# A change to a kernel

A Trainium2 kernel in raw Bass. Each change is traced through the code before it is run; then its result is given, and at the end why.

## The inputs

From the reference program:

~~~python
kernel_name = 'mk_xattn_ffn_d1_seqx_r4_475a6a'
~~~

The reference program's inputs, by name, type and shape:

~~~text
x: float32 [2, 512, 512]
ctx_2048: float32 [2, 1024, 512]
L0_xattn_q_w: float32 [512, 512]
L0_xattn_q_b: float32 [512]
L0_xattn_k_w: float32 [512, 512]
L0_xattn_k_b: float32 [512]
L0_xattn_v_w: float32 [512, 512]
L0_xattn_v_b: float32 [512]
L0_xattn_k_img_w: float32 [512, 512]
L0_xattn_k_img_b: float32 [512]
L0_xattn_v_img_w: float32 [512, 512]
L0_xattn_v_img_b: float32 [512]
L0_xattn_o_w: float32 [512, 512]
L0_xattn_o_b: float32 [512]
L0_xattn_norm_q_w: float32 [512]
L0_xattn_norm_k_w: float32 [512]
L0_xattn_norm_k_img_w: float32 [512]
L0_ffn_in_gamma: float32 [512]
L0_ffn_in_beta: float32 [512]
L0_ffn_agg_w: float32 [512, 512]
L0_ffn_agg_b: float32 [512]
L0_ffn_pn_gamma: float32 [512]
L0_ffn_pn_beta: float32 [512]
L0_ffn_d1_w: float32 [512, 2048]
L0_ffn_d1_b: float32 [2048]
L0_ffn_d2_w: float32 [2048, 512]
L0_ffn_d2_b: float32 [512]
L0_ffn_bc_w: float32 [512, 512]
L0_ffn_bc_b: float32 [512]
L0_ffn_gate_w: float32 [512, 512]
L0_ffn_gate_b: float32 [512]
L0_ffn_out_gamma: float32 [512]
L0_ffn_out_beta: float32 [512]
~~~

## The kernel

This version passes the check below. Parts that the changes do not touch are left out, as marked.

~~~python
from contextlib import ExitStack
import numpy as np
import concourse.bass as bass
from concourse import mybir
F32 = mybir.dt.float32
F32R = mybir.dt.float32r
ALU = mybir.AluOpType
ACT = mybir.ActivationFunctionType
AX = mybir.AxisListType
P = 128
D = 512
KC = D // P
NB = 2
TOK = 512
KEYS = 1024
IMG = 257
IMG_CHUNK = IMG // P
NH = 16
HD = D // NH
HPG = P // HD
NG = NH // HPG
QH = TOK // 2
NU = 2 * NB * NG
CH = KEYS // P
PAIRS = 6
NP = 2
XS = 6
F_EVERY = 3
LEAD = 4
HID = 2048
K_STEPS = 4
CHUNKS = 1
EPS_LN = 1e-5
EPS = 1e-6
SCALE = 1.0 / float(np.sqrt(np.float32(HD)))
COLS = ['L0_xattn_q_b', 'L0_xattn_k_b', 'L0_xattn_k_img_b', 'L0_xattn_norm_q_w', 'L0_xattn_norm_k_w',
        'L0_xattn_norm_k_img_w', 'L0_xattn_v_b', 'L0_xattn_v_img_b', 'L0_ffn_in_gamma', 'L0_ffn_in_beta',
        'L0_ffn_pn_gamma', 'L0_ffn_pn_beta']
QB, KB, KIB, NQ, NK, NKI, VB, VIB, ING, INB, PNG, PNB = range(len(COLS))
ROWS = ['L0_xattn_o_b', 'L0_ffn_gate_b', 'L0_ffn_out_gamma', 'L0_ffn_out_beta']
R_O, R_GATE, R_OG, R_OB = range(4)
def make_plan():
    plan = []
    add = lambda *e: plan.append(e)
    def proj(tile):
        kind = TILES[tile]
        for oc in range(KC):
            for piece in range(2 if kind[0] == 'k' and kind[2] == 0 else 1):
                add('proj', tile, oc, piece)
    def v(b, chunks):
        for c in chunks:
            add('v', b, c)
            if c == IMG_CHUNK:
                add('vimg', b)
            add('vstore', b, c)
# ... lines 56 to 102 left out
    ahead = 8 + LEAD
    extra = {}
    def at(step, *e):
        extra.setdefault(step, []).append(e)
    def closed(s):
        while any((s + n + ahead) % 8 == 1 for n in range(1, KC // CHUNKS)):
            s += 1
        return s
# ... lines 111 to 122 left out
        at(s + 1, 'ch_turn', 1 + k)
        s = closed(s + 2)
        for kc in range(KC):
            at(s + kc // CHUNKS, 'ch_d1', k, kc)
        s += KC // CHUNKS
        at(s, 'ch_gelu', k)
        at(s + 1, 'ch_hT', k)
        s = closed(s + 2)
        for m in range(KC):
            at(s + m // CHUNKS, 'ch_d2', k, m)
        s += KC // CHUNKS
        at(s, 'ch_sum', k)
        if k < K_STEPS - 1:
            at(s, 'ch_stat', 3 + k)
        s += 1
    at(s, 'ch_turn', 1 + K_STEPS)
    at(s + 1, 'ch_bc')
    at(s + 2, 'ch_spread', 0)
    at(s + 2, 'ch_spread', 1)
    s += 3
    at(s, 'res2')
    for f in range(8):
        if f >= 6:
            s = max(s, 8 * NU)
        while (s + 4 + ahead) % 8 == 1 and s + 4 < 8 * NU:
            s += 1
        at(s, 'f_stat', f)
        at(s + 1, 'f_norm', f)
        at(s + 2, 'f_turn', f)
        at(s + 3, 'f_gate', f, 0)
        at(s + 4, 'f_gate', f, 1)
        at(s + 5, 'f_exp', f)
        at(s + 6, 'f_sig', f)
        at(s + 8, 'f_stat2', f)
        at(s + 9, 'f_out', f)
        s += F_EVERY
    cut = {s for s, es in extra.items() for e in es if e[0] in ('ch_d1', 'ch_d2', 'f_gate') and e[2] > 0
           and not any(x[:2] == e[:2] and x[2] == 0 for x in es)}
    for k in range(4):
        s = 8 * NG * (k + 1) + (1 if k < 3 else 0)
        for n in range(2):
            while s in cut:
                s += 1
            extra.setdefault(s, []).insert(n if k == 3 else 0, ('o', k, n))
            s += 1 if k < 3 else 0
    for t in range(ahead):
        add('S1', t)
    last = max(max(extra), 8 * NU)
    for r in range(last + 1):
        if r < 8 * NU:
            add('S2', r)
            if r % 8 == 0 and r > 0 and r // 8 + 2 < NU:
                add('load', r // 8 + 2)
            if r % 8 == 1 and r // 8 + 1 < NU and r > 8:
                add('load_v', r // 8 + 1)
        if 1 <= r <= 8 * NU:
            add('PV', r - 1)
            if r % 8 == 0:
                add('attn', r // 8 - 1)
        t = r + ahead
        if t % 8 == 1 and t // 8 <= NU:
            add('shift', t // 8 - 1)
        if r < 12:
            add('late', r)
        for e in extra.get(r, []):
            plan.append(e)
        if t < 8 * NU:
            add('S1', t)
        if t % 8 == 0 and t <= 8 * NU:
            add('logs', t // 8 - 1)
    first = [i for i, e in enumerate(plan) if e == ('S1', 8)][0]
    plan.insert(first + 1, ('logs', 0))
    first = [i for i, e in enumerate(plan) if e == ('S1', 9)][0]
    plan.insert(first + 1, ('shift', 0))
    return plan
TILES = [('q', 1), ('q', 0), ('k', 0, 0), ('k', 0, 1), ('k', 1, 0), ('k', 1, 1)]
SPLITS = ['wq', 'wki', 'wk', 'c00', 'c01', 'wvi', 'wv', 'c10', 'c11']
JOBS = {'xT': 'dve', 'proj': 'act', 'sumsq': 'act', 'v': 'act', 'vimg': 'act', 'shift': 'dve', 'o': 'dve',
        'ch_turn': 'dve', 'ch_agg': 'dve', 'ch_d1': 'dve', 'ch_hT': 'dve', 'ch_d2': 'dve', 'ch_sum': 'dve',
        'ch_bc': 'dve', 'ch_spread': 'dve', 'f_turn': 'act', 'f_gate': 'dve'}
PV_BANK = 6
SHARED_BANK = 7
def build(nc, T, out):
    plan = make_plan()
    jobs = [e for e in plan if e[0] in JOBS and not (e[0] in ('ch_d1', 'ch_d2') and e[2] < KC - 1)
            and not (e[0] == 'f_gate' and e[2] == 0)]
    for n, e in enumerate(plan):
        if e[0] in ('ch_d1', 'ch_d2', 'f_gate') and e[2] == 0:
            end = plan.index((e[0], e[1], 1 if e[0] == 'f_gate' else KC - 1))
            within = [x for x in plan[n:end] if x[0] in JOBS and x[:2] != e[:2]]
            assert not within, within
    job_at = {e: n for n, e in enumerate(jobs)}
    n_first = next(n for n, e in enumerate(jobs) if e[0] == 'shift')
    bank_of = [n % 8 if n < n_first else SHARED_BANK for n in range(len(jobs))]
    def emptied(n):
        eng = JOBS[jobs[n][0]]
        return eng, sum(JOBS[e[0]] == eng for e in jobs[:n + 1])
    def before_in_bank(bank, n):
        return max((m for m in range(n) if bank_of[m] == bank), default=None)
    def pieces(tile):
        kind = TILES[tile]
        if kind[0] == 'q':
            return [('wq', 0, 512, 0, 512, QB, None)]
        if kind[2] == 1:
            return [('wk', 0, 512, 0, 512, KB, NK)]
        return [('wki', 0, IMG + 1, 0, IMG, KIB, NKI), ('wk', IMG - 1, 512, IMG, 512, KB, NK)]
    def unit(u):
        k = u // NG
        return 1 - k // NB, k % NB, u % NG
    def pair_slot(u, j):
        n = 2 * u + j // 2
        return n % PAIRS, j % 2, n // PAIRS
    ctx = ExitStack()
    with ctx:
        base = (nc.sbuf_base + 63) // 64 * 64
        KB_ = 1024
        def sb(name, shape, dt, off):
            return nc.alloc_sbuf_tensor_at(name, shape, dt, offset=base + int(off))
        kst = sb("kst", [P, PAIRS, 2, KEYS], F32R, 0)
        qst = sb("qst", [P, PAIRS, 2, QH], F32R, 48 * KB_)
        o = 60 * KB_
        colp = sb("colp", [P, len(COLS), KC], F32, o); o += 256
        rows = sb("rows", [P, 4, D], F32, o); o += 8 * KB_
        chrow = sb("chrow", [P, D], F32, o); o += 2 * KB_
        d1b = sb("d1b", [P, D], F32, o)
# ... lines 248 to 301 left out
        xTt = sb("xTt", [P, 2, KC, P], F32, arena + 8 * KB_)
        zt = sb("zt", [P, 3, D], F32, arena + 12 * KB_)
        attT = sb("attT", [P, NG, QH], F32, rest + 17 * KB_)
        bcb1 = sb("bcb1", [P, D], F32, rest + 21 * KB_)
        x2s = sb("x2s", [P, XS, D], F32, rest + 23 * KB_)
        def residual(f):
            return x2s[:, f, :] if f < XS else x2e[:, f - XS, :]
        psum = ctx.enter_context(nc.psum_tensor("psum", [P, 8, 512], F32))
        score1 = psum[:, 0:4, :].rearrange("p (a b) n -> p a (b n)", a=2)
        score2 = psum[:, 4:6, :].rearrange("p b n -> p (b n)")
        kscr = nc.dram_tensor("kscr", (2, NB, D, KEYS), F32).ap()
        qscr = nc.dram_tensor("qscr", (2, 2, D, NB * QH), F32).ap()
        vscr = nc.dram_tensor("vscr", (NB, CH, P, D), F32).ap()
        def sem(name):
            return ctx.enter_context(nc.semaphore(name))
# ... lines 317 to 326 left out
        job_done = sem("job_done")
        emptied_by = {'act': sem("emptied_by_act"), 'dve': sem("emptied_by_dve")}
# ... lines 329 to 336 left out
        max_done = sem("max_done")
        exp1_done = sem("exp1_done")
        ln_done = sem("ln_done")
        negc_done = sem("negc_done")
        shift_loaded = [sem(f"shift_loaded{i}") for i in range(2)]
        s2_done = sem("s2_done")
        exp2_done = sem("exp2_done")
        pv_done = sem("pv_done")
        attn_done = sem("attn_done")
        act_order = sem("act_order")
        dve_order = sem("dve_order")
        pool_order = sem("pool_order")
        qw_ready = sem("qw_ready")
        ones_ready = sem("ones_ready")
        res_loaded = sem("res_loaded")
        res_ready = sem("res_ready")
        late_loaded = {n: sem("loaded_" + n) for n in ('wo', 'wg', 'agg', 'd1', 'd2', 'bc')}
        chx_zero = sem("chx_zero")
        row_loaded = sem("row_loaded")
        ch_stats = sem("ch_stats")
        ch_rstd = sem("ch_rstd")
        ch_norm = sem("ch_norm")
        gelu_in = sem("gelu_in")
        gelu_done = sem("gelu_done")
        tb_ready = sem("tb_ready")
        f_stats = sem("f_stats")
        f_rstd = sem("f_rstd")
        x2n_done = sem("x2n_done")
        z_ready = sem("z_ready")
        z_exp = sem("z_exp")
        z_clamped = sem("z_clamped")
        gate_done = sem("gate_done")
        mix_done = sem("mix_done")
        x2b_ready = sem("x2b_ready")
        out_ready = sem("out_ready")
        out_stored = sem("out_stored")
        pieces_before = [sum(len(pieces(t)) for t in range(n)) * KC for n in range(7)]
        f_stat_count = {e: n + 1 for n, e in enumerate(e for e in plan if e[0] in ('f_stat', 'f_stat2'))}
        def stores_of(tiles):
            return 16 * (4 * tiles // 2)
        n_const = 4 + 3 + 4 + 2
        i_split = {n: i for i, n in enumerate(SPLITS)}
        tok_of = {('k', 0, 0): 'c00', ('k', 0, 1): 'c01', ('k', 1, 0): 'c10', ('k', 1, 1): 'c11'}
        def last_job(test):
            return max(n for n, e in enumerate(jobs) if test(e))
        split_after = {
            'c00': last_job(lambda e: e[0] == 'proj' and e[1] == 0),
            'c01': last_job(lambda e: e[0] == 'proj' and e[1] == 1),
            'wvi': last_job(lambda e: e[0] == 'proj' and e[1] == 1),
            'c10': last_job(lambda e: e[0] in ('v', 'vimg') and e[1] == 0 and (e[0] == 'vimg' or e[2] < 4)),
            'c11': last_job(lambda e: e[0] == 'v' and e[1] == 0),
        }
        last_k = last_job(lambda e: e[0] == 'proj')
        last_v = last_job(lambda e: e[0] == 'v')
        block = ctx.enter_context(nc.Block())
        @block.sync
        def _(sp):
            x_t = T['x'].rearrange("b (q p) d -> p b q d", p=P)
            def load_raw(i):
                name = SPLITS[i]
                if name[0] == 'w':
                    src = T[name].rearrange("(k p) n -> p k n", p=P)
                else:
                    c0 = int(name[1]) * KEYS + int(name[2]) * 512
                    src = T['ctxT'].rearrange("(k p) n -> p k n", p=P)[:, :, c0:c0 + 512]
                sp.dma_start(raw[:, i % 2], src).then_inc(raw_loaded[i % 2], 16)
# ... lines 403 to 409 left out
            def split(i):
                if i + 2 < len(SPLITS):
                    sp.wait_ge(lo_done, i + 1)
                    load_raw(i + 2)
            def norm(tile):
                kind = TILES[tile]
                for oc in range(KC):
                    n = KC * tile + oc
                    if kind[0] == 'q':
                        dst = qscr[:, kind[1], oc * P:(oc + 1) * P, :]
                    else:
                        dst = kscr[:, kind[1], oc * P:(oc + 1) * P, 512 * kind[2]:512 * kind[2] + 512]
                    sp.wait_ge(norm_done, n + 1)
                    sp.dma_start(dst.rearrange("s p n -> p s n"), hl[:, n % 2].bitcast(F32)).then_inc(hl_stored[n % 2], 16)
            def vstore(b, c):
                i = CH * b + c
                n = job_at[('vimg', b)] if c == IMG_CHUNK else job_at[('v', b, c)]
                sp.wait_ge(emptied_by['act'], emptied(n)[1])
                sp.dma_start(vscr[b, c], vbuf[:, i % 2, :]).then_inc(v_stored[i % 2], 16)
            def load(u):
                h, b, g = unit(u)
                if u == 0:
# ... lines 432 to 435 left out
                    sp.wait_ge(job_done, job_at[('xT', 0, 3)] + 1)
                    sp.wait_ge(lo_done, len(SPLITS))
                if u == 2:
                    for s in range(2):
# ... lines 440 to 455 left out
            def load_v(u):
                h, b, g = unit(u)
                if u == 0:
                    for s in range(2):
                        sp.wait_ge(v_stored[s], 16 * CH)
                    sp.wait_ge(job_done, last_k + 1)
                if u >= 2:
                    sp.wait_ge(pv_done, 8 * (u - 1))
                sp.dma_start(vring[:, u % 2], vscr[b, :, :, P * g:P * (g + 1)].rearrange("c p n -> p c n")).then_inc(v_loaded[u % 2], 16)
            def shift(u):
                sp.wait_ge(emptied_by['dve'], emptied(job_at[('shift', u)])[1])
                slot = pair_slot(u, 0)[0]
                for part in range(2):
                    row = 96 + 2 * part
                    sp.dma_start(qst[row:row + 2, slot:slot + 2].rearrange("s a b n -> s (a b) n").bitcast(F32),
                                 crow[:, part, :].bitcast(F32)).then_inc(shift_loaded[u % 2], 16)
            def ch_row():
                sp.wait_ge(emptied_by['dve'], emptied(job_at[('o', 1, 1)])[1])
                sp.wait_ge(chx_zero, 1)
                for b in range(NB):
                    sp.dma_start(chx[b:b + 1, :], x2s[P - 1:P, 2 * b + 1, :]).then_inc(row_loaded, 16)
            def f_out(f):
                h, b, _ = unit(NG * (f // 2))
                sp.wait_ge(out_ready, f + 1)
                sp.dma_start(out.rearrange("b (q p) d -> b q p d", p=P)[b, 2 * h + f % 2], residual(f))\
                  .then_inc(out_stored, 16)
            steps = {'split': split, 'norm': norm, 'vstore': vstore, 'load': load, 'load_v': load_v, 'shift': shift,
                     'ch_row': ch_row, 'f_out': f_out}
            for e in plan:
                if e[0] in steps:
                    steps[e[0]](*e[1:])
            sp.wait_ge(out_stored, 16 * 8)
        @block.tensor
        def _(pe):
            def open_bank(n):
                m = before_in_bank(bank_of[n], n)
                if m is not None:
                    eng, count = emptied(m)
                    pe.wait_ge(emptied_by[eng], count)
                return psum[:, bank_of[n], :]
            def xT(h, n):
                job = job_at[('xT', h, n)]
                ps = open_bank(job)
                if job == 0:
                    pe.wait_ge(const_loaded, 16 * n_const)
                pe.wait_ge(xn_done, 4 * (1 - h) + n + 1)
                for kc in range(KC):
                    mm = pe.transpose(ps[:, kc * P:(kc + 1) * P], xin[:, 4 * h + n, kc * P:(kc + 1) * P], ident[:, :])
                mm.then_inc(job_done, 1)
            def three_passes(ps, left, right):
                for kc in range(KC):
                    for a, b in ((0, 0), (0, 1), (1, 0)):
                        mm = pe.matmul(ps, left(a, kc), right(b, kc), start=(kc == 0 and a + b == 0), stop=(kc == KC - 1 and a == 1))
                return mm
            def proj(tile, oc, piece):
                kind = TILES[tile]
                w, c0, c1 = pieces(tile)[piece][:3]
                job = job_at[('proj', tile, oc, piece)]
                ps = open_bank(job)
                if oc == 0 and piece == 0:
                    if kind[0] == 'q':
                        pe.wait_ge(emptied_by['dve'], emptied(job_at[('xT', kind[1], 3)])[1])
                        pe.wait_ge(lo_done, i_split['wq'] + 1)
                    else:
                        pe.wait_ge(lo_done, max(i_split[tok_of[kind]], i_split['wk']) + 1)
                x = token_parts[1 - kind[1] if kind[0] == 'q' else kind[2]]
                wt = w_parts[w]
                three_passes(ps[:, 0:c1 - c0], lambda a, kc: wt[:, a, kc, oc * P:(oc + 1) * P],
                             lambda a, kc: x[:, a, kc, c0:c1]).then_inc(job_done, 1)
            def sumsq(tile):
                ps = open_bank(job_at[('sumsq', tile)])
                if tile == 0:
                    pe.wait_ge(ones_ready, 1)
                pe.wait_ge(sumsq_added, tile + 1)
                pe.matmul(ps, inv_d[:, :].to_broadcast([P, P]), ssum[:, :], start=True, stop=True).then_inc(job_done, 1)
            def v_job(job, b, c, w):
                ps = open_bank(job)
                pe.wait_ge(lo_done, i_split[w] + 1)
                pe.wait_ge(lo_done, i_split[f"c{b}{c // 4}"] + 1)
                x = token_parts[c // 4]
                wt = w_parts[w]
                t0 = (c % 4) * P
                three_passes(ps, lambda a, kc: x[:, a, kc, t0:t0 + P], lambda a, kc: wt[:, a, kc, :]).then_inc(job_done, 1)
            def v(b, c):
                v_job(job_at[('v', b, c)], b, c, 'wvi' if c < IMG_CHUNK else 'wv')
            def vimg(b):
                v_job(job_at[('vimg', b)], b, IMG_CHUNK, 'wvi')
            def bank_before_attention(bank):
                eng, count = emptied(before_in_bank(bank, n_first))
                pe.wait_ge(emptied_by[eng], count)
            def S1(t):
                u, s = t // 8, t % 8
                j, qt = s // 2, s % 2
# ... lines 549 to 554 left out
                else:
                    pe.wait_ge(exp1_done, t - 1)
                for half in range(2):
                    mm = pe.matmul(score1[:, t % 2, half * 512:(half + 1) * 512], qst[0:96, slot, jj, qt * P:(qt + 1) * P],
# ... lines 559 to 575 left out
            def PV(r):
# ... lines 577 to 584 left out
                for j in range(HPG):
                    mm = pe.matmul(psum[32 * j:32 * j + 32, PV_BANK, 0:QH], vring[:, u % 2, c, 32 * j:32 * j + 32],
                                   prob[:, r % NP, j * QH:(j + 1) * QH], start=(c == 0), stop=(c == 7))
                mm.then_inc(pv_done, 1)
            def shift(u):
                ps = open_bank(job_at[('shift', u)])
                pe.wait_ge(negc_done, u + 1)
                for qt in range(2):
                    mm = pe.transpose(ps[0:8, qt * P:(qt + 1) * P], negc[:, u % 2, qt * 8:qt * 8 + 8], ident[:, :])
                mm.then_inc(job_done, 1)
            def o(k, n):
                ps = open_bank(job_at[('o', k, n)])
                pe.wait_ge(attn_done, NG * (k + 1))
                if k == 0:
                    pe.wait_ge(late_loaded['wo'], 16)
                for g in range(NG):
                    mm = pe.matmul(ps, attT[:, g, n * P:(n + 1) * P], wo[:, g, :], start=(g == 0), stop=(g == NG - 1))
                mm.then_inc(job_done, 1)
            def ch_turn(i):
                ps = open_bank(job_at[('ch_turn', i)])
                src = chx
                if i == 1 + K_STEPS:
                    pe.wait_ge(emptied_by['dve'], emptied(job_at[('ch_sum', K_STEPS - 1)])[1])
                    src = th
                else:
                    pe.wait_ge(ch_norm, i + 2)
                for kc in range(KC):
                    mm = pe.transpose(ps[:, kc * 32:(kc + 1) * 32], src[:, kc * P:(kc + 1) * P], ident[0:32, 0:32])
                mm.then_inc(job_done, 1)
            def thin(ps, w):
                for kc in range(KC):
                    mm = pe.matmul(ps[0:32, :], tT[:, kc, :], w[:, kc, :], start=(kc == 0), stop=(kc == KC - 1))
                mm.then_inc(job_done, 1)
            def ch_agg():
                ps = open_bank(job_at[('ch_agg',)])
                pe.wait_ge(late_loaded['agg'], 16)
                thin(ps, aggbc)
            def ch_d1(k, kc):
                ps = psum[:, SHARED_BANK, :]
                if kc == 0:
                    open_bank(job_at[('ch_d1', k, KC - 1)])
                    if k == 0:
                        pe.wait_ge(late_loaded['d1'], 64)
                for j in range(4):
                    mm = pe.matmul(ps[32 * j:32 * j + 32, :], tT[:, kc, :], d1[:, kc, 512 * j:512 * (j + 1)],
                                   start=(kc == 0), stop=(kc == KC - 1))
                if kc == KC - 1:
                    mm.then_inc(job_done, 1)
            def ch_hT(k):
                ps = open_bank(job_at[('ch_hT', k)])
                pe.wait_ge(gelu_done, k + 1)
                for m in range(4):
                    mm = pe.transpose(ps[:, m * P:(m + 1) * P], hb[:, m * P:(m + 1) * P], ident[:, :])
                mm.then_inc(job_done, 1)
            def ch_d2(k, j):
                ps = psum[:, SHARED_BANK, :]
                if j == 0:
                    open_bank(job_at[('ch_d2', k, KC - 1)])
                    if k == 0:
                        pe.wait_ge(late_loaded['d2'], 64)
                for m in range(4):
                    mm = pe.matmul(ps[32 * m:32 * m + 32, :], hT[:, m, 32 * j:32 * j + 32], d2[:, 4 * j + m, :],
                                   start=(j == 0), stop=(j == 3))
                if j == KC - 1:
                    mm.then_inc(job_done, 1)
            def ch_sum(k):
                ps = open_bank(job_at[('ch_sum', k)])
                pe.matmul(ps[0:32, :], sel[:, :], hb[:, :], start=True, stop=True).then_inc(job_done, 1)
            def ch_bc():
                ps = open_bank(job_at[('ch_bc',)])
                pe.wait_ge(late_loaded['bc'], 16)
                thin(ps, aggbc)
            def ch_spread(b):
                ps = open_bank(job_at[('ch_spread', b)])
                pe.wait_ge(emptied_by['dve'], emptied(job_at[('ch_bc',)])[1])
                pe.matmul(ps, ident[0:32, b:b + 1].to_broadcast([32, P]), chx[:, :], start=True, stop=True).then_inc(job_done, 1)
            def f_turn(f):
                ps = open_bank(job_at[('f_turn', f)])
                pe.wait_ge(x2n_done, f + 1)
                for kc in range(KC):
                    mm = pe.transpose(ps[:, kc * P:(kc + 1) * P], x2n[:, f % 2, kc * P:(kc + 1) * P], ident[:, :])
                mm.then_inc(job_done, 1)
            def f_gate(f, half):
                ps = psum[:, SHARED_BANK, :]
                if half == 0:
                    open_bank(job_at[('f_gate', f, 1)])
                    if f == 0:
                        pe.wait_ge(late_loaded['wg'], 16)
                for kc in (2 * half, 2 * half + 1):
                    mm = pe.matmul(ps, xTt[:, f % 2, kc, :], wg[:, kc, :], start=(kc == 0), stop=(kc == KC - 1))
                if half == 1:
                    mm.then_inc(job_done, 1)
            steps = {'xT': xT, 'proj': proj, 'sumsq': sumsq, 'v': v, 'vimg': vimg, 'S1': S1, 'S2': S2, 'PV': PV,
                     'shift': shift, 'o': o, 'ch_turn': ch_turn, 'ch_agg': ch_agg, 'ch_d1': ch_d1, 'ch_hT': ch_hT,
                     'ch_d2': ch_d2, 'ch_sum': ch_sum, 'ch_bc': ch_bc, 'ch_spread': ch_spread, 'f_turn': f_turn,
                     'f_gate': f_gate}
            for e in plan:
                if e[0] in steps:
                    steps[e[0]](*e[1:])
        @block.scalar
        def _(act):
            for dst, src in ((colp[:], T['cols']), (ident[:, :], T['ident']), (sel[:, :], T['sel'])):
                act.dma_start(dst, src).then_inc(const_loaded, 16)
            act.dma_start(ind_in[:, :], T['ind']).then_inc(const_loaded, 16)
            for i, n in enumerate(('d2_b', 'agg_b', 'bc_b')):
                act.dma_start(chrow[32 * i:32 * i + 32, :], T[n].partition_broadcast(32)).then_inc(const_loaded, 16)
            for j in range(4):
                act.dma_start(d1b[32 * j:32 * j + 32, :], T['d1_b'][512 * j:512 * (j + 1)].partition_broadcast(32)).then_inc(const_loaded, 16)
            act.dma_start(rows[:, 0:2, :], T['rows'][0:2].partition_broadcast(P)).then_inc(const_loaded, 16)
            act.dma_start(rows[:, 2:4, :], T['rows'][2:4].partition_broadcast(P)).then_inc(const_loaded, 16)
            links = [0]
            def link(ins):
                links[0] += 1
                ins.then_inc(act_order, 1)
                act.wait_ge(act_order, links[0])
            def rstd(dst, var, eps):
                link(act.activation(dst, var, ACT.Ln, bias=eps))
                return act.activation(dst, dst, ACT.Exp, scale=-0.5)
            def split(i):
                name = SPLITS[i]
                act.wait_ge(raw_loaded[i % 2], 16 * (i // 2 + 1))
                if name in split_after:
                    act.wait_ge(job_done, split_after[name] + 1)
                dst = w_parts[name] if name[0] == 'w' else token_parts[int(name[2])]
                act.activation(dst[:, 0], raw[:, i % 2], ACT.Copy).then_inc(hi_done, 1)
            def xstat(h):
                act.wait_ge(x_mean, 2 - h)
                rstd(rs[:, 4 * h:4 * h + 4], mv[:, 4 * h:4 * h + 4, 1], epsln[:, 0:1]).then_inc(x_rstd, 1)
            def proj(tile, oc, piece):
                _, c0, _, k0, k1, bias, _ = pieces(tile)[piece]
                job = job_at[('proj', tile, oc, piece)]
                if oc == 0 and piece == 0:
                    if tile >= 1:
                        act.wait_ge(sumsq_added, tile)
                    if tile == 0:
                        act.wait_ge(ind_ready, 1)
                if tile >= 2 and piece == 0:
                    act.wait_ge(norm_done, KC * (tile - 2) + oc + 1)
                act.wait_ge(job_done, job + 1)
                src = psum[:, bank_of[job], k0 - c0:k1 - c0]
                b = colp[:, bias, oc:oc + 1]
                act.activation(raw4[:, tile % 2, oc, k0:k1], src, ACT.Identity, bias=b)
                act.activation(sq4[:, oc, k0:k1], src, ACT.Square, bias=b).then_inc(emptied_by['act'], 1)
            def sumsq(tile):
                job = job_at[('sumsq', tile)]
                if tile >= 2:
                    act.wait_ge(norm_done, KC * (tile - 1))
                act.wait_ge(job_done, job + 1)
                r = rt[:, tile % 2, :]
                n = emptied(job)[1]
                act.activation(r, psum[:, bank_of[job], :], ACT.Ln, bias=epsf[:, 0:1]).then_inc(emptied_by['act'], 1)
                act.wait_ge(emptied_by['act'], n)
                act.activation(r, r, ACT.Exp, scale=-0.5).then_inc(rms_done, 1)
            def v(b, c):
                i = CH * b + c
                job = job_at[('v', b, c)]
                if i >= 2:
                    act.wait_ge(v_stored[i % 2], 16 * (i // 2))
                act.wait_ge(job_done, job + 1)
                act.copy(vbuf[:, i % 2, :], psum[:, bank_of[job], :]).then_inc(emptied_by['act'], 1)
            def vimg(b):
                job = job_at[('vimg', b)]
                act.wait_ge(emptied_by['act'], emptied(job_at[('v', b, IMG_CHUNK)])[1])
                act.wait_ge(job_done, job + 1)
                act.copy(vbuf[0:1, (CH * b + IMG_CHUNK) % 2, :], psum[0:1, bank_of[job], :]).then_inc(emptied_by['act'], 1)
            def exp1(t):
                u, s = t // 8, t % 8
                j, qt = s // 2, s % 2
                act.wait_ge(max_done, t + 1)
                for st, (k0, k1) in enumerate(((0, IMG), (IMG, KEYS))):
                    col = qt * 8 + st * 4 + j
                    s1 = score1[:, t % 2, k0:k1]
                    ins = act.activation(s1, s1, ACT.Exp, bias=negm[:, u % 2, col:col + 1], accum_out=esum[:, u % 2, col:col + 1])
                ins.then_inc(exp1_done, 1)
            def S1(t):
                if t >= 1:
                    exp1(t - 1)
                if t == 8 * NU - 1:
                    exp1(t)
            def S2(r):
                act.wait_ge(s2_done, r + 1)
                if r >= NP:
                    act.wait_ge(pv_done, r - NP + 1)
                act.activation(prob[:, r % NP, :], score2, ACT.Exp).then_inc(exp2_done, 1)
            def logs(u):
                act.wait_ge(exp1_done, 8 * (u + 1))
                act.activation(lnl[:, u % 2, :], esum[:, u % 2, :], ACT.Ln).then_inc(ln_done, 1)
            def ch_stat(i):
                act.wait_ge(ch_stats, i + 1)
                rstd(crs[0:32, :], cmv[0:32, 1:2], (epsln if i == 0 else epsf)[0:32, 0:1]).then_inc(ch_rstd, 1)
            def ch_gelu(k):
                act.wait_ge(gelu_in, k + 1)
                act.activation(hb[:, :], hb[:, :], ACT.Gelu).then_inc(gelu_done, 1)
                act.preload_act_table_set("natural_log_exp_and_others")
            def f_stat(f):
                act.wait_ge(f_stats, f_stat_count[('f_stat', f)])
                rstd(frs[:, f % 2, 0:1], fmv[:, f % 2, 0, 1:2], epsln[:, 0:1]).then_inc(f_rstd, 1)
            def f_turn(f):
                job = job_at[('f_turn', f)]
                act.wait_ge(job_done, job + 1)
                act.copy(xTt[:, f % 2].rearrange("p k n -> p (k n)"), psum[:, bank_of[job], :]).then_inc(emptied_by['act'], 1)
            def f_exp(f):
                z = zt[:, f % 3, :]
                act.wait_ge(z_ready, f + 1)
                act.activation(z, z, ACT.Exp, scale=-1.0).then_inc(z_exp, 1)
            def f_sig(f):
                z = zt[:, f % 3, :]
                act.wait_ge(z_clamped, f + 1)
                link(act.activation(z, z, ACT.Ln, bias=1.0))
                act.activation(z, z, ACT.Exp, scale=-1.0).then_inc(gate_done, 1)
            def f_stat2(f):
                act.wait_ge(f_stats, f_stat_count[('f_stat2', f)])
                rstd(frs[:, f % 2, 1:2], fmv[:, f % 2, 1, 1:2], epsf[:, 0:1]).then_inc(f_rstd, 1)
            act.preload_act_table_set("natural_log_exp_and_others")
            act.wait_ge(ones_ready, 1)
            act.wait_ge(const_loaded, 16 * n_const)
            steps = {'split': split, 'xstat': xstat, 'proj': proj, 'sumsq': sumsq, 'v': v, 'vimg': vimg, 'S1': S1,
                     'S2': S2, 'logs': logs, 'ch_stat': ch_stat, 'ch_gelu': ch_gelu, 'f_stat': f_stat, 'f_turn': f_turn,
                     'f_exp': f_exp, 'f_sig': f_sig, 'f_stat2': f_stat2}
            for e in plan:
                if e[0] in steps:
                    steps[e[0]](*e[1:])
        @block.vector
        def _(dve):
            links = [0]
            def link(ins):
                links[0] += 1
                ins.then_inc(dve_order, 1)
                dve.wait_ge(dve_order, links[0])
            dve.memset(epsln[:, :], EPS_LN)
            dve.memset(epsf[:, :], EPS)
            dve.memset(inv_d[:, :], 1.0 / D).then_inc(ones_ready, 1)
            dve.wait_ge(const_loaded, 16 * n_const)
            dve.tensor_copy(ind[:, :], ind_in[:, :]).then_inc(ind_ready, 1)
            dve.tensor_scalar(qw[:, :], colp[:, NQ, :], SCALE, None, ALU.mult)
            dve.tensor_tensor(vbias[:, :], colp[:, VB, :], colp[:, VIB, :], ALU.add).then_inc(qw_ready, 1)
            def stats(src, st, mean_var):
                link(dve.bn_stats(st, src))
                return dve.bn_aggr(mean_var, st)
            def split(i):
                name = SPLITS[i]
                dst = w_parts[name] if name[0] == 'w' else token_parts[int(name[2])]
                dve.wait_ge(hi_done, i + 1)
                dve.tensor_tensor(dst[:, 1], raw[:, i % 2], dst[:, 0], ALU.subtract).then_inc(lo_done, 1)
            def xstat(h):
                dve.wait_ge(x_loaded[h], 32)
                for n in range(4):
                    dve.bn_stats(bst[:, 4 * h + n, :], xin[:, 4 * h + n, :]).then_inc(dve_order, 1)
                links[0] += 4
                dve.wait_ge(dve_order, links[0])
                for n in range(4):
                    ins = dve.bn_aggr(mv[:, 4 * h + n, :], bst[:, 4 * h + n, :])
                ins.then_inc(x_mean, 1)
            def xnorm(h):
                dve.wait_ge(x_mean, 2 - h)
                dve.wait_ge(x_rstd, 2 - h)
                for n in range(4):
                    i = 4 * h + n
                    dve.tensor_scalar(xin[:, i, :], xin[:, i, :], mv[:, i, 0:1], rs[:, i:i + 1], ALU.subtract, ALU.mult)\
                       .then_inc(xn_done, 1)
            def xT(h, n):
                job = job_at[('xT', h, n)]
                dve.wait_ge(job_done, job + 1)
                src = psum[:, bank_of[job], :].rearrange("p (k n) -> p k n", k=KC)
                dst = token_parts[1 - h]
                cols = slice(n * P, (n + 1) * P)
                link(dve.tensor_copy(dst[:, 0, :, cols], src))
                dve.tensor_tensor(dst[:, 1, :, cols], src, dst[:, 0, :, cols], ALU.subtract).then_inc(emptied_by['dve'], 1)
            def norm(tile):
                kind = TILES[tile]
                dve.wait_ge(rms_done, tile + 1)
                for oc in range(KC):
                    n = KC * tile + oc
                    x = raw4[:, tile % 2, oc, :]
                    for _, _, _, k0, k1, _, w in pieces(tile):
                        wcol = qw[:, oc:oc + 1] if w is None else colp[:, w, oc:oc + 1]
                        ins = dve.scalar_tensor_tensor(x[:, k0:k1], x[:, k0:k1], wcol, rt[:, tile % 2, k0:k1], ALU.mult, ALU.mult)
                    link(ins)
# ... lines 863 to 865 left out
                    dve.tensor_tensor(hl[:, n % 2, 1, :], x, hl[:, n % 2, 0, :], ALU.subtract).then_inc(norm_done, 1)
            def S1(t):
                u, s = t // 8, t % 8
                j, qt = s // 2, s % 2
                dve.wait_ge(s1_done, t + 1)
                for st, (k0, k1) in enumerate(((0, IMG), (IMG, KEYS))):
                    col = qt * 8 + st * 4 + j
                    ins = dve.tensor_reduce(negm[:, u % 2, col:col + 1], score1[:, t % 2, k0:k1], AX.X, ALU.max, negate=True)
                ins.then_inc(max_done, 1)
            def attn(u):
                g = u % NG
                dve.wait_ge(pv_done, 8 * (u + 1))
                if u >= NG and g == 0:
                    dve.wait_ge(job_done, job_at[('o', u // NG - 1, 1)] + 1)
                dve.tensor_scalar(attT[:, g, :], psum[:, PV_BANK, 0:QH], vbias[:, g:g + 1], None, ALU.add).then_inc(attn_done, 1)
            def shift(u):
                job = job_at[('shift', u)]
                dve.wait_ge(ln_done, u + 1)
                dve.wait_ge(max_done, 8 * (u + 1))
                dve.tensor_tensor(negc[:, u % 2, :], negm[:, u % 2, :], lnl[:, u % 2, :], ALU.subtract).then_inc(negc_done, 1)
                if u >= 1:
                    dve.wait_ge(shift_loaded[(u - 1) % 2], 16 * 2 * ((u + 1) // 2))
                dve.wait_ge(job_done, job + 1)
                src = psum[0:8, bank_of[job], 0:QH]
                link(dve.tensor_copy(crow[:, 0, :], src))
                dve.tensor_tensor(crow[:, 1, :], src, crow[:, 0, :], ALU.subtract).then_inc(emptied_by['dve'], 1)
            def o(k, n):
                job = job_at[('o', k, n)]
                f = 2 * k + n
                dve.wait_ge(res_ready, f + 1)
                dve.wait_ge(job_done, job + 1)
                dve.tensor_tensor(residual(f), psum[:, bank_of[job], :], residual(f), ALU.add).then_inc(emptied_by['dve'], 1)
            def ch_stat(i):
                src = chx if i < 2 else th
                if i == 0:
                    dve.wait_ge(row_loaded, 32)
                elif i == 1:
                    dve.wait_ge(ch_norm, 1)
                else:
                    job = job_at[('ch_agg',)] if i == 2 else job_at[('ch_sum', i - 3)]
                    dve.wait_ge(emptied_by['dve'], emptied(job)[1])
                stats(src[:, :], cst[0:32, :], cmv[0:32, :]).then_inc(ch_stats, 1)
            def ch_ln(i):
                src = chx if i < 2 else th
                dve.wait_ge(ch_stats, i + 1)
                dve.wait_ge(ch_rstd, i + 1)
                dve.tensor_scalar(chx[:, :], src[:, :], cmv[0:32, 0:1], crs[0:32, 0:1], ALU.subtract, ALU.mult).then_inc(ch_norm, 1)
            def ch_turn(i):
                job = job_at[('ch_turn', i)]
                dve.wait_ge(job_done, job + 1)
                for kc in range(KC):
                    src = psum[:, bank_of[job], kc * 32:(kc + 1) * 32]
                    if i == 1 + K_STEPS:
                        ins = dve.tensor_copy(tT[:, kc, :], src)
# ... lines 920 to 923 left out
            def ch_agg():
                job = job_at[('ch_agg',)]
                dve.wait_ge(job_done, job + 1)
                dve.tensor_tensor(th[:, :], psum[0:32, bank_of[job], :], chrow[32:64, :], ALU.add).then_inc(emptied_by['dve'], 1)
            def ch_d1(k, kc):
                if kc < KC - 1:
                    return
                job = job_at[('ch_d1', k, KC - 1)]
                dve.wait_ge(job_done, job + 1)
                dve.tensor_tensor(hb[:, :], psum[:, bank_of[job], :], d1b[:, :], ALU.add).then_inc(gelu_in, 1)
                dve.wait_ge(gelu_in, k + 1)
                dve.engine_nop().then_inc(emptied_by['dve'], 1)
            def ch_hT(k):
                job = job_at[('ch_hT', k)]
                dve.wait_ge(job_done, job + 1)
                dve.tensor_copy(hT[:].rearrange("p k n -> p (k n)"), psum[:, bank_of[job], :]).then_inc(emptied_by['dve'], 1)
            def ch_d2(k, j):
                if j < KC - 1:
                    return
                job = job_at[('ch_d2', k, KC - 1)]
                dve.wait_ge(job_done, job + 1)
                dve.tensor_copy(hb[:, :], psum[:, bank_of[job], :]).then_inc(emptied_by['dve'], 1)
            def ch_sum(k):
                job = job_at[('ch_sum', k)]
                dve.wait_ge(tb_ready, k + 1)
                dve.wait_ge(job_done, job + 1)
                dve.tensor_tensor(th[:, :], psum[0:32, bank_of[job], :], th[:, :], ALU.add).then_inc(emptied_by['dve'], 1)
            def ch_bc():
                job = job_at[('ch_bc',)]
                dve.wait_ge(job_done, job + 1)
                dve.tensor_tensor(chx[:, :], psum[0:32, bank_of[job], :], chrow[64:96, :], ALU.add).then_inc(emptied_by['dve'], 1)
            def ch_spread(b):
                job = job_at[('ch_spread', b)]
                dve.wait_ge(job_done, job + 1)
                dve.tensor_copy((bcb0, bcb1)[b][:, :], psum[:, bank_of[job], :]).then_inc(emptied_by['dve'], 1)
            def f_stat(f):
                dve.wait_ge(emptied_by['dve'], emptied(job_at[('o', f // 2, f % 2)])[1])
                stats(residual(f), fst[:, f % 2, 0, :], fmv[:, f % 2, 0, :]).then_inc(f_stats, 1)
            def f_norm(f):
                if f >= 2:
                    dve.wait_ge(mix_done, f - 1)
                dve.wait_ge(f_stats, f_stat_count[('f_stat', f)])
                dve.wait_ge(f_rstd, f_stat_count[('f_stat', f)])
                dve.tensor_scalar(x2n[:, f % 2, :], residual(f), fmv[:, f % 2, 0, 0:1], frs[:, f % 2, 0:1], ALU.subtract, ALU.mult)\
                   .then_inc(x2n_done, 1)
            def f_gate(f, half):
                if half == 0:
                    return
                job = job_at[('f_gate', f, 1)]
                if f >= 3:
                    dve.wait_ge(out_ready, f - 2)
                dve.wait_ge(job_done, job + 1)
                dve.tensor_tensor(zt[:, f % 3, :], psum[:, bank_of[job], :], rows[:, R_GATE, :], ALU.add).then_inc(z_ready, 1)
                dve.wait_ge(z_ready, f + 1)
                dve.engine_nop().then_inc(emptied_by['dve'], 1)
            def f_stat2(f):
                dve.wait_ge(mix_done, f + 1)
                stats(zt[:, f % 3, :], fst[:, f % 2, 1, :], fmv[:, f % 2, 1, :]).then_inc(f_stats, 1)
            def f_out(f):
                z = zt[:, f % 3, :]
                dve.wait_ge(f_stats, f_stat_count[('f_stat2', f)])
                dve.wait_ge(f_rstd, f_stat_count[('f_stat2', f)])
                dve.wait_ge(x2b_ready, f + 1)
                link(dve.tensor_scalar(z, z, fmv[:, f % 2, 1, 0:1], frs[:, f % 2, 1:2], ALU.subtract, ALU.mult))
                link(dve.tensor_tensor(z, z, rows[:, R_OG, :], ALU.mult))
                dve.tensor_tensor(residual(f), z, residual(f), ALU.add).then_inc(out_ready, 1)
            steps = {'split': split, 'xstat': xstat, 'xnorm': xnorm, 'xT': xT, 'norm': norm, 'S1': S1, 'attn': attn,
                     'shift': shift, 'o': o, 'ch_stat': ch_stat, 'ch_ln': ch_ln, 'ch_turn': ch_turn, 'ch_agg': ch_agg,
                     'ch_d1': ch_d1, 'ch_hT': ch_hT, 'ch_d2': ch_d2, 'ch_sum': ch_sum, 'ch_bc': ch_bc,
                     'ch_spread': ch_spread, 'f_stat': f_stat, 'f_norm': f_norm, 'f_gate': f_gate,
                     'f_stat2': f_stat2, 'f_out': f_out}
            for e in plan:
                if e[0] in steps:
                    steps[e[0]](*e[1:])
        @block.gpsimd
        def _(pool):
            links = [0]
            def link(ins):
                links[0] += 1
                ins.then_inc(pool_order, 1)
                pool.wait_ge(pool_order, links[0])
            def sumsq(tile):
                pool.wait_ge(emptied_by['act'], emptied(job_at[('proj', tile, KC - 1, len(pieces(tile)) - 1)])[1])
                if tile >= 1:
                    pool.wait_ge(job_done, job_at[('sumsq', tile - 1)] + 1)
                link(pool.tensor_tensor(ssum[:, :], sq4[:, 0, :], sq4[:, 1, :], ALU.add))
                link(pool.tensor_tensor(ssum[:, :], ssum[:, :], sq4[:, 2, :], ALU.add))
                pool.tensor_tensor(ssum[:, :], ssum[:, :], sq4[:, 3, :], ALU.add).then_inc(sumsq_added, 1)
            def load_res(f):
                h, b, _ = unit(NG * (f // 2))
                pool.dma_start(residual(f), T['x'][b, (2 * h + f % 2) * P:(2 * h + f % 2 + 1) * P, :]).then_inc(res_loaded, 16)
            def add_o_bias(f):
                pool.tensor_tensor(residual(f), residual(f), rows[:, R_O, :], ALU.add).then_inc(res_ready, 1)
            def res2():
                pool.wait_ge(job_done, job_at[('ch_d1', K_STEPS - 1, KC - 1)] + 1)
                for f in range(XS, 8):
                    load_res(f)
                pool.wait_ge(res_loaded, 16 * 8)
                for f in range(XS, 8):
                    add_o_bias(f)
            def phase2():
                pool.wait_ge(job_done, last_v + 1)
                for s in range(2):
                    pool.wait_ge(hl_stored[s], stores_of(6))
                    pool.wait_ge(v_stored[s], 16 * CH)
                pool.wait_ge(ind_placed, 16 * 2 * PAIRS)
                for f in range(XS):
                    load_res(f)
                pool.dma_start(wo[:], T['wo'].rearrange("(k p) n -> p k n", p=P)).then_inc(late_loaded['wo'], 16)
            def late(i):
                if i == 0:
                    pool.wait_ge(res_loaded, 16 * XS)
                    for f in range(XS):
                        add_o_bias(f)
                elif i == 1:
                    pool.dma_start(aggbc[:], T['agg'].rearrange("(k p) n -> p k n", p=P)).then_inc(late_loaded['agg'], 16)
                elif i == 2:
                    pool.dma_start(wg[:], T['wg'].rearrange("(k p) n -> p k n", p=P)).then_inc(late_loaded['wg'], 16)
                elif i < 7:
                    kc = i - 3
                    pool.dma_start(d1[:, kc, :], T['d1'][kc * P:(kc + 1) * P, :]).then_inc(late_loaded['d1'], 16)
                elif i < 11:
                    c = 4 * (i - 7)
                    pool.dma_start(d2[:, c:c + 4, :], T['d2'][c * P:(c + 4) * P, :].rearrange("(k p) n -> p k n", p=P))\
                        .then_inc(late_loaded['d2'], 16)
                else:
                    pool.wait_ge(max_done, 24)
                    pool.memset(chx[:, :], 0.0).then_inc(chx_zero, 1)
            def ch_d1(k, kc):
                if kc > 0:
                    return
                pool.wait_ge(ch_norm, 3 + k)
                pool.tensor_tensor(th[:, :], th[:, :], chrow[0:32, :], ALU.add).then_inc(tb_ready, 1)
            def ch_d2(k, j):
                if k == 0 and j == 0:
                    pool.dma_start(aggbc[:], T['bc'].rearrange("(k p) n -> p k n", p=P)).then_inc(late_loaded['bc'], 16)
            def f_norm(f):
                pool.wait_ge(x2n_done, f + 1)
                pool.tensor_tensor(residual(f), residual(f), rows[:, R_OB, :], ALU.add).then_inc(x2b_ready, 1)
            def f_exp(f):
                z = zt[:, f % 3, :]
                pool.wait_ge(z_exp, f + 1)
                pool.tensor_scalar(z, z, 1e18, 0.0, ALU.min, ALU.max).then_inc(z_clamped, 1)
            def f_sig(f):
                h, b, _ = unit(NG * (f // 2))
                z = zt[:, f % 3, :]
                pool.wait_ge(gate_done, f + 1)
                if f < 2:
                    pool.wait_ge(emptied_by['dve'], emptied(job_at[('ch_spread', 1)])[1])
                link(pool.tensor_tensor(z, z, (bcb0, bcb1)[b][:, :], ALU.mult))
                pool.tensor_tensor(z, z, x2n[:, f % 2, :], ALU.add).then_inc(mix_done, 1)
            steps = {'sumsq': sumsq, 'phase2': phase2, 'late': late, 'res2': res2, 'ch_d1': ch_d1, 'ch_d2': ch_d2, 'f_norm': f_norm,
                     'f_exp': f_exp, 'f_sig': f_sig}
            for e in plan:
                if e[0] in steps:
                    steps[e[0]](*e[1:])
def kernel(**inputs):
    import concourse.bacc as bacc
    from concourse.bass_utils import run_bass_kernel_spmd
    get = lambda n: np.asarray(inputs[n])
    eye = np.eye(P, dtype=np.float32)
    ind = np.zeros((4, KEYS), np.float32)
    ind[0::2, :IMG] = 1
    ind[1::2, IMG:] = 1
    host = {
        'x': get('x'),
        'ctxT': get('ctx_2048').reshape(NB * KEYS, D).T,
        'wq': get('L0_xattn_q_w').T, 'wk': get('L0_xattn_k_w').T, 'wki': get('L0_xattn_k_img_w').T,
        'wv': get('L0_xattn_v_w').T, 'wvi': get('L0_xattn_v_img_w').T, 'wo': get('L0_xattn_o_w').T,
        'wg': get('L0_ffn_gate_w'), 'agg': get('L0_ffn_agg_w'), 'bc': get('L0_ffn_bc_w'),
        'd1': get('L0_ffn_d1_w'), 'd2': get('L0_ffn_d2_w'),
        'cols': np.stack([get(n).reshape(KC, P).T for n in COLS], axis=1),
        'rows': np.stack([get(n) for n in ROWS]),
        'agg_b': get('L0_ffn_agg_b'), 'd2_b': get('L0_ffn_d2_b'), 'bc_b': get('L0_ffn_bc_b'),
        'd1_b': get('L0_ffn_d1_b'),
        'ident': eye, 'ind': ind, 'sel': np.tile(eye[:32, :32], (4, 1)),
    }
    nc = bacc.Bacc("TRN2", target_bir_lowering=False, num_devices=1)
    arrays = {n: np.ascontiguousarray(a) for n, a in host.items()}
    T = {n: nc.dram_tensor(n, a.shape, F32, kind="ExternalInput").ap() for n, a in arrays.items()}
    out = nc.dram_tensor("out", (NB, TOK, D), F32, kind="ExternalOutput").ap()
# ... lines 1105 to 1108 left out
~~~

## The check

Each version is built for the chip and then run in the instruction-level simulator with its race detector on. The run must end, and the outputs must be finite and agree with the reference within bounds. A version can fail by a data race, a semaphore race, a deadlock, NaN or inf, wrong values, a read of memory that it has not written, or a refusal by the build. The simulator fills memory that was never written with NaN and refuses most reads of bytes that still belong to an earlier tile. The race detector takes semaphore waits and drains, with what follows from them, as order. Queue order serves between TensorE's matmuls and transposes, except in the row-tile case below; on another engine it does not order a compute instruction's write after an earlier compute instruction's read, whatever the distance. It also counts as data races, when nothing orders them, two engines on one PSUM bank and 32-partition quadrant, reads included; two matmuls from different row tiles of one tiling mode into one bank and quadrant; and two Pool instructions in which different Q7 cores both read or both write the same 16 partitions, the cores being counted from each operand's start partition. A wait on an engine's compute instruction covers its earlier compute instructions. Most reads of SBUF or PSUM bytes last written under another tensor's name are refused, padding included.

## Change 1, to the kernel above

~~~diff
--- before.py
+++ after.py
@@ -146,15 +146,9 @@
             s = max(s, 8 * NU)
         while (s + 4 + ahead) % 8 == 1 and s + 4 < 8 * NU:
             s += 1
-        at(s, 'f_stat', f)
-        at(s + 1, 'f_norm', f)
-        at(s + 2, 'f_turn', f)
-        at(s + 3, 'f_gate', f, 0)
-        at(s + 4, 'f_gate', f, 1)
-        at(s + 5, 'f_exp', f)
-        at(s + 6, 'f_sig', f)
-        at(s + 8, 'f_stat2', f)
-        at(s + 9, 'f_out', f)
+        for n, e in ((0, ('f_stat', f)), (1, ('f_norm', f)), (2, ('f_turn', f)), (3, ('f_gate', f, 0)), (4, ('f_gate', f, 1)),
+                     (5, ('f_exp', f)), (6, ('f_sig', f)), (8, ('f_stat2', f)), (9, ('f_out', f))):
+            extra.setdefault(s + n, []).insert(0, e)
         s += F_EVERY
     cut = {s for s, es in extra.items() for e in es if e[0] in ('ch_d1', 'ch_d2', 'f_gate') and e[2] > 0
            and not any(x[:2] == e[:2] and x[2] == 0 for x in es)}
@@ -214,6 +208,10 @@
     job_at = {e: n for n, e in enumerate(jobs)}
     n_first = next(n for n, e in enumerate(jobs) if e[0] == 'shift')
     bank_of = [n % 8 if n < n_first else SHARED_BANK for n in range(len(jobs))]
+    in_plan = {e: n for n, e in enumerate(plan)}
+    n_late = next(n for n, e in enumerate(jobs) if in_plan[e] > in_plan[('S1', 8 * NU - 1)] and e[0].startswith('f_'))
+    for n in range(n_late, len(jobs)):
+        bank_of[n] = (SHARED_BANK, 0, 1, 2, 3)[(n - n_late) % 5]
     def emptied(n):
         eng = JOBS[jobs[n][0]]
         return eng, sum(JOBS[e[0]] == eng for e in jobs[:n + 1])
@@ -364,7 +362,6 @@
         x2n_done = sem("x2n_done")
         z_ready = sem("z_ready")
         z_exp = sem("z_exp")
-        z_clamped = sem("z_clamped")
         gate_done = sem("gate_done")
         mix_done = sem("mix_done")
         x2b_ready = sem("x2b_ready")
@@ -489,7 +486,9 @@
         def _(pe):
             def open_bank(n):
                 m = before_in_bank(bank_of[n], n)
-                if m is not None:
+                if n >= n_late and bank_of[n] != SHARED_BANK and m < n_first:
+                    pe.wait_ge(exp1_done, 8 * NU)
+                elif m is not None:
                     eng, count = emptied(m)
                     pe.wait_ge(emptied_by[eng], count)
                 return psum[:, bank_of[n], :]
@@ -665,7 +664,7 @@
                     mm = pe.transpose(ps[:, kc * P:(kc + 1) * P], x2n[:, f % 2, kc * P:(kc + 1) * P], ident[:, :])
                 mm.then_inc(job_done, 1)
             def f_gate(f, half):
-                ps = psum[:, SHARED_BANK, :]
+                ps = psum[:, bank_of[job_at[('f_gate', f, 1)]], :]
                 if half == 0:
                     open_bank(job_at[('f_gate', f, 1)])
                     if f == 0:
@@ -789,7 +788,7 @@
                 act.activation(z, z, ACT.Exp, scale=-1.0).then_inc(z_exp, 1)
             def f_sig(f):
                 z = zt[:, f % 3, :]
-                act.wait_ge(z_clamped, f + 1)
+                act.wait_ge(z_exp, f + 1)
                 link(act.activation(z, z, ACT.Ln, bias=1.0))
                 act.activation(z, z, ACT.Exp, scale=-1.0).then_inc(gate_done, 1)
             def f_stat2(f):
@@ -973,9 +972,10 @@
                 if f >= 3:
                     dve.wait_ge(out_ready, f - 2)
                 dve.wait_ge(job_done, job + 1)
-                dve.tensor_tensor(zt[:, f % 3, :], psum[:, bank_of[job], :], rows[:, R_GATE, :], ALU.add).then_inc(z_ready, 1)
-                dve.wait_ge(z_ready, f + 1)
-                dve.engine_nop().then_inc(emptied_by['dve'], 1)
+                z = zt[:, f % 3, :]
+                dve.tensor_tensor(z, psum[:, bank_of[job], :], rows[:, R_GATE, :], ALU.add).then_inc(emptied_by['dve'], 1)
+                dve.wait_ge(emptied_by['dve'], emptied(job)[1])
+                dve.tensor_scalar(z, z, -41.0, None, ALU.max).then_inc(z_ready, 1)
             def f_stat2(f):
                 dve.wait_ge(mix_done, f + 1)
                 stats(zt[:, f % 3, :], fst[:, f % 2, 1, :], fmv[:, f % 2, 1, :]).then_inc(f_stats, 1)
@@ -1060,10 +1060,6 @@
             def f_norm(f):
                 pool.wait_ge(x2n_done, f + 1)
                 pool.tensor_tensor(residual(f), residual(f), rows[:, R_OB, :], ALU.add).then_inc(x2b_ready, 1)
-            def f_exp(f):
-                z = zt[:, f % 3, :]
-                pool.wait_ge(z_exp, f + 1)
-                pool.tensor_scalar(z, z, 1e18, 0.0, ALU.min, ALU.max).then_inc(z_clamped, 1)
             def f_sig(f):
                 h, b, _ = unit(NG * (f // 2))
                 z = zt[:, f % 3, :]
@@ -1073,7 +1069,7 @@
                 link(pool.tensor_tensor(z, z, (bcb0, bcb1)[b][:, :], ALU.mult))
                 pool.tensor_tensor(z, z, x2n[:, f % 2, :], ALU.add).then_inc(mix_done, 1)
             steps = {'sumsq': sumsq, 'phase2': phase2, 'late': late, 'res2': res2, 'ch_d1': ch_d1, 'ch_d2': ch_d2, 'f_norm': f_norm,
-                     'f_exp': f_exp, 'f_sig': f_sig}
+                     'f_sig': f_sig}
             for e in plan:
                 if e[0] in steps:
                     steps[e[0]](*e[1:])
~~~

### Trace

1. The diff, in order.
- `make_plan`: the nine `f_*` events of each f go in with `insert(0, e)` instead of being appended, at the same steps.
- `bank_of`: jobs from `n_late` on rotate over banks 7, 0, 1, 2, 3 instead of staying in `SHARED_BANK`.
- `z_clamped`: the semaphore is removed.
- `open_bank`: a first late use of banks 0 to 3 waits on `exp1_done` reaching 8*NU.
- PE `f_gate`: `ps` is taken from `bank_of`.
- ACT `f_sig`: waits on `z_exp`, not `z_clamped`.
- DVE `f_gate`: the add increments `emptied_by['dve']`, a wait follows, then an in-place max with -41 increments `z_ready`.
- Pool `f_exp`: the clamp and its `steps` entry go.

2. Plan order. In a regular stretch, step s_f holds f_stat(f), f_gate(f-1,0), f_sig(f-2) and f_out(f-3); the insertion reverses the old order to exactly this list. Can a queue now wait on something behind it? DVE f_stat(f) waits for the emptying of `('o', f // 2, f % 2)`. For f = 6 the step is at least 128, and both o(3,n) are inserted at positions 0 and 1 of their step. The `cut` set depends on steps only, so it is unchanged. `f_stat_count` is computed from the new plan, and DVE and ACT both walk that plan, so `f_stats` and `f_rstd` counts agree. f_gate(f,1) waits `out_ready` >= f-2, given by f_out(f-3) at or before s_f, and it runs at s_f+4. No cycle appears.

3. Does the assertion on jobs inside an f_gate pair still hold? The halves sit at s+3 and s+4. f_turn(f+1) is at s+5 or later and f_turn(f-1) at s-1 or earlier. All `ch_*` events end before the first f step. A shift at s+4 is skipped by the `while` line, and `o` is kept out by `cut`. The assertion holds.

4. `n_late`. NU = 16, so S1 ends at t = 127; ahead = 12, so it is issued in round 115. The f = 6 and 7 events start at s >= 128, so f_turn(6), f_gate(6), f_turn(7) and f_gate(7) all lie at or beyond `n_late`. Banks 0 to 3 last held score1. Is that area free? `pe.wait_ge(exp1_done, 8 * NU)` needs 128, the last exp1 increment, and each exp1 first waits `max_done`, so the DVE reduction of those banks is past as well. That closes the score banks.

5. Clamp. exp(41) is about 6.4e17, near the old 1e18 ceiling, and finite in fp32. `tensor_scalar(z, z, -41.0, None, ALU.max)` is SBUF to SBUF with an immediate, legal on DVE. It reads z after `dve.wait_ge(emptied_by['dve'], emptied(job)[1])`, which orders it behind the add. ACT f_exp waits `z_ready` f+1, now given by the max. ACT f_sig waits `z_exp` f+1, its own engine's completed exp. Pool f_sig still waits `gate_done`. The removed Pool block took only the `z_exp` wait and the `z_clamped` increment with it. These edges are whole.

6. The bank rotation also moves a wait. PE f_gate(f,0) reads `xTt[:, f % 2, kc, :]`. The writer is ACT f_turn(f): `act.copy(xTt[:, f % 2]...).then_inc(emptied_by['act'], 1)`. Which line orders the read after the write? f_gate has `open_bank(job_at[('f_gate', f, 1)])` and, for f == 0 only, the `wg` wait. Before the change every such job was in bank 7, and the job before f_gate(f) was f_turn(f); open_bank therefore waited on the ACT copy of f_turn(f). The xTt dependency rested on that bank wait alone.

7. After the change, by hand for f = 7. The last jobs are o(3,0), o(3,1), f_turn(6), f_gate(6), f_turn(7), f_gate(7). If f_gate(7) is job n, f_turn(7) is n-1, in the neighbouring bank of the cycle. `before_in_bank` for n gives n-5 when both are late, here o(3,0), whose emptier is DVE. Otherwise it gives an older job or the `exp1_done` branch. None is f_turn(7), since neighbouring entries of (7, 0, 1, 2, 3) always differ. The same holds for f = 6: f_turn(6) is n-1 and the bank differs.

8. Can another PE wait cover it? Past round 128 there is no S2, PV or S1. Between f_turn(7) and f_gate(7,0) PE executes nothing of another kind. f_turn(7) itself waits `x2n_done` 8; through f_norm(7) that reaches `f_rstd` and `mix_done` 6, all ACT work queued before the f_turn(7) copy. The `exp1_done` value 128 is also given by an ACT instruction earlier than any late f_turn copy, so it does not cover a later one. `emptied_by['dve']` for o(3,0) follows `res_ready` and PE's own `job_done`, never the xTt copy.

9. So PE issues the transposes of f_turn(7), then matmuls that read xTt[:, 1]. Meanwhile ACT waits for `job_done` of f_turn(7) and then writes xTt[:, 1]. The Trainium skill's overview says the engines have independent instruction streams synchronised only through semaphores. PE's read of the SBUF tile is unordered with ACT's write. The stale bytes would be those of f = 5, so wrong gate values would follow, but the unordered pair is met first.

10. Remaining places. The reverse order, ACT overwriting xTt[:, f % 2] after PE's f_gate(f-2), is closed by ACT's `act.wait_ge(job_done, job + 1)`, since f_gate(f-2) precedes on PE. DVE's read of the f_gate bank waits `job_done`. Reuse of a late bank by job n+5 waits for its emptying. bn statistics, `x2n` and `zt` keep their waits `mix_done`, `out_ready` and `x2b_ready`. The left-out parts of ch_turn, load, norm and kernel do not bear on this.

11. Weighing: the semaphores remain countable and no cycle exists, the clamp is numerically sound, and the score banks are guarded. The one fault is the lost order of ACT's xTt copy before PE's f_gate read, present on every schedule for at least f = 6 and 7. The race detector should report it as a data race on xTt, ahead of any comparison of values.

Verdict before the run: it fails with a data race (chance of passing: 3 in 100).

### Result

The version failed with a data race.

~~~text
RaceCondition: Single-core race (core 0)
WRITE(xTt_108) without proper synchronization with prior op READ(xTt_108) which is PE instruction #2169, but this WRITE is only synchronized with PE instructions through #2168.
Prior Instruction I-3406 :  PE Matmult wait:S[loaded_wg]>=16 out=[dt.float32@psum_set:[[4096, 128], [1, 512]]] in=[dt.float32@wg_97_set:[[2048, 128], [1, 512]], dt.float32@xTt_108_set:[[1024, 128], [1, 128]]] start_tensor_calc=True stop_tensor_calc=False tile_size=(128, 128) tile_position=(0, 0) 
Current Instruction I-4573 : ACT TensorCopy wait:S[job_done]>=115 out=[dt.float32@xTt_108_set:[[1024, 128], [1, 512]]] in=[dt.float32@psum_set+3584:[[4096, 128], [1, 512]]]  update:S[emptied_by_act]++1
~~~

## Trying a fix

Step 6 of the trace found this fault. I-4573 is ACT's `f_turn(0)` copy: job 114, so `job_done` 115, from bank 3584/512 = 7. I-3406 is PE's `f_gate(0, 0)` read, with the `loaded_wg` wait and output in bank 0. PE #2169 needs its own wait for that copy.

~~~diff
--- before.py
+++ after.py
@@ -668,4 +668,5 @@
                 if half == 0:
                     open_bank(job_at[('f_gate', f, 1)])
+                    pe.wait_ge(emptied_by['act'], emptied(job_at[('f_turn', f)])[1])
                     if f == 0:
                         pe.wait_ge(late_loaded['wg'], 16)
~~~

The count from `emptied` is the one that ACT's copy of `f_turn(f)` completes, so every `f_gate` read of `xTt` follows its write, whichever banks the rotation gives. That copy, and the ACT work queued ahead of it, wait only for work no later in the plan than `f_turn(f)`, so no cycle arises. Bank reuse, `zt`, `x2n` and the statistics keep their waits when recounted. A second fault hidden by the first, perhaps in memory laid out by left-out lines, is the remaining risk, and a small one. Chance of passing: 93 in 100.

The patched version passed the check.

The run confirms that waiting for `f_turn(f)`'s copy removes the race and that the race hid no second fault that this check finds; the patched version was not run on a chip. The patch cures the fault. It orders only what the gate's reads need, and the bank rotation, the new plan order and the DVE clamp all stay. PE gives up starting a gate before its own input is written, which was never valid. No other printed place needs mending.

## Why change 1 failed

In the passing kernel both jobs used `SHARED_BANK`, so the gate's `open_bank` wait for an emptied bank also stood for the written `xTt` tile. The rule that decides comes from the code and the message. The Trainium skill's overview agrees: engines run independent streams ordered only by semaphores. A chip could be harmed too, since the gate matmuls can read bytes from before the copy (not run).

The trace in hindsight. The forecast of a data race on `xTt` was right, by the true cause. Step 6 decided it: "The xTt dependency rested on that bank wait alone".

Step 7 is false in "The last jobs are o(3,0), o(3,1), f_turn(6)" and in "n-5 when both are late, here o(3,0)". `f_turn(0)` is late, so it lies in round 116 or after, and `f_turn(5)` comes at least 15 rounds later, at 131 or after. Both `o` jobs start from step 128 and move only past `cut` steps: either those of `ch_*` work, which ends before the first f step, or a single gate step. So both precede `f_turn(5)`. Counting back from f_gate(7): f_turn(7), f_gate(6), f_turn(6), f_gate(5), f_turn(5). So n-5 is f_turn(5), emptied by ACT. Step 8 repeats the slip in "`emptied_by['dve']` for o(3,0)". That older copy still does not cover f_turn(7).

The result settles that f = 0 is late as well, which the trace had left open. The patched version passed with one wait that names the copy, which bears out that the rest of the change was sound under this check.

To carry over. When jobs that shared one PSUM bank are spread over several, list what each bank-emptied wait also ordered, such as the SBUF tile written by the emptying copy, and check that another wait still covers that tile's reader.
